# A change to a kernel

A Trainium2 kernel in Tile. Each change is traced through the code before it is run; then its result is given, and at the end why.

## The inputs

From the reference program:

~~~python
kernel_name = 'mk_decoder_postln_d1_seqx_r8_1e11f3'
~~~

The reference program's inputs, by name, type and shape:

~~~text
x: float32 [32, 64, 256]
ctx_512: float32 [32, 64, 64]
L0_attn_memory: float32 [256, 128]
L0_attn_Wq: float32 [1024, 256]
L0_attn_Wk: float32 [1024, 128]
L0_attn_Wv: float32 [1024, 128]
L0_attn_Wo: float32 [256, 1024]
L0_attn_log_beta: float32 [8]
L0_attn_g_state: float32 [256]
L0_attn_b_state: float32 [256]
L0_attn_g_mem: float32 [128]
L0_attn_b_mem: float32 [128]
L0_xattn_Wq: float32 [2048, 256]
L0_xattn_w_kc_q: float32 [16, 128, 192]
L0_xattn_w_kc_kv: float32 [16, 128, 64]
L0_xattn_W_qr: float32 [16, 192, 64]
L0_xattn_W_kr: float32 [16, 64, 64]
L0_xattn_Wo: float32 [256, 2048]
L0_ffn_weight: float32 [256, 256]
L0_ffn_scale_weight: float32 [256]
L0_ffn_bias: float32 [256]
~~~

## The kernel

This version passes the check below.

~~~python
from contextlib import ExitStack
import numpy as np
import concourse.bass as bass
import concourse.tile as tile
from concourse import mybir
from concourse.masks import make_identity
from concourse._compat import with_exitstack
F32 = mybir.dt.float32
AF = mybir.ActivationFunctionType
ALU = mybir.AluOpType
AX = mybir.AxisListType
PSUM = bass.MemoryType.PSUM
P = 128
NT = 2048
D = 256
NPAIR = NT // (2 * P)
H = 8
N = 256
MD = 128
STEPS = 3
NEWTON = 7
XG = 8
DC = 64
EPS = 1e-5
TOP = 8
NS = D + H
SLACK = 1e-3
STREAMS = 3
GUESS = (-0.472, 2.806)
@with_exitstack
def decoder_kernel(ctx: ExitStack, tc: tile.TileContext, t: dict, out: bass.AP):
    nc = tc.nc
    const = ctx.enter_context(tc.tile_pool(name="const", bufs=1))
    ps_s = ctx.enter_context(tc.tile_pool(name="ps_s", bufs=3, space=PSUM))
    ps_t = ctx.enter_context(tc.tile_pool(name="ps_t", bufs=2, space=PSUM))
    ps_m = ctx.enter_context(tc.tile_pool(name="ps_m", bufs=2, space=PSUM))
    ps_o = ctx.enter_context(tc.tile_pool(name="ps_o", bufs=1, space=PSUM))
    nc.scalar.add_instruction(
        mybir.InstLoadActFuncSet(
            name=nc.get_next_instruction_name(), engine=mybir.EngineType.Activation, ins=[], outs=[], act_func_set_id=6
        )
    )
    ident = const.tile([P, P], F32, name="ident")
    make_identity(nc, ident)
    eps = const.tile([P, 1], F32, name="eps")
    nc.gpsimd.memset(eps, EPS)
    one = const.tile([P, 1], F32, name="one")
    nc.gpsimd.memset(one, 1.0)
    first = const.tile([P, 2 * H, TOP], F32, name="first")
    nc.gpsimd.memset(first, 1.0)
    nc.gpsimd.memset(first[:, :, 0:1], 0.0)
    inv_k = const.tile([P, 1, TOP], F32, name="inv_k")
    rsq_k = const.tile([P, 1, TOP], F32, name="rsq_k")
    for k in range(TOP):
        nc.gpsimd.memset(inv_k[:, :, k : k + 1], 1.0 / (k + 1))
        nc.gpsimd.memset(rsq_k[:, :, k : k + 1], float(1.0 / np.sqrt(k + 1)))
    WK = const.tile([P, 2, H, N], F32, name="WK")
    VK = const.tile([P, 2, H, N], F32, name="VK")
    VO = const.tile([P, 2, H, NS], F32, name="VO")
    B = const.tile([P, 2, XG * P], F32, name="B")
    C = const.tile([P, XG, D], F32, name="C")
    fw = const.tile([P, 2, D], F32, name="fw")
    fb = const.tile([P, D], F32, name="fb")
    gb = const.tile([P, 2, 2], F32, name="gb")
    kvr = const.tile([P, NT // P, DC], F32, name="kvr")
    sums = const.tile([P, NPAIR, STEPS, 2, H], F32, name="sums")
    small = ctx.enter_context(tc.tile_pool(name="small", bufs=4))
    def ln_apply(dst, x2, n):
        st = small.tile([P, 2, 6], F32, tag="ln_st", name="ln_st")
        mv = small.tile([P, 2, 2], F32, tag="ln_mv", name="ln_mv")
        rs = small.tile([P, 2], F32, tag="ln_rs", name="ln_rs")
        tt = small.tile([P, 2], F32, tag="ln_tt", name="ln_tt")
        for j in range(n):
            nc.vector.bn_stats(st[:, j, :], x2[:, j, :])
            nc.vector.bn_aggr(mv[:, j, :], st[:, j, :])
        var = mv[:, 0:n, 1]
        rs, tt = rs[:, 0:n], tt[:, 0:n]
        nc.scalar.activation(rs, var, AF.Ln, bias=eps)
        nc.scalar.activation(rs, rs, AF.Exp, scale=-0.5)
        nc.vector.scalar_tensor_tensor(tt, var, EPS, rs, ALU.add, ALU.mult)
        nc.vector.scalar_tensor_tensor(tt, tt, -0.5, rs, ALU.mult, ALU.mult)
        nc.vector.scalar_tensor_tensor(rs, tt, 1.5, rs, ALU.add, ALU.mult)
        for j in range(n):
            nc.vector.tensor_scalar(
                dst[:, j, :], x2[:, j, :], mv[:, j, 0:1], rs[:, j : j + 1], ALU.subtract, ALU.mult
            )
    with tc.tile_pool(name="aprep", bufs=1) as ap1, tc.tile_pool(name="aload", bufs=3) as ap3:
        mem = ap1.tile([P, 2, MD], F32, name="mem")
        nc.sync.dma_start(mem, t["memory"].rearrange("(c p) d -> p c d", p=P))
        gbm = ap1.tile([P, 2], F32, name="gbm")
        nc.sync.dma_start(gbm[:, 0:1], t["g_mem"].rearrange("(p o) -> p o", o=1))
        nc.sync.dma_start(gbm[:, 1:2], t["b_mem"].rearrange("(p o) -> p o", o=1))
        hb = ap1.tile([P, H], F32, name="hb")
        nc.sync.dma_start(hb, t["log_beta"].partition_broadcast(P))
        for c in range(2):
            nc.scalar.dma_start(gb[:, c, 0:1], t["g_state"][c * P : (c + 1) * P].rearrange("(p o) -> p o", o=1))
            nc.scalar.dma_start(gb[:, c, 1:2], t["b_state"][c * P : (c + 1) * P].rearrange("(p o) -> p o", o=1))
        nc.scalar.activation(hb, hb, AF.Exp)
        nc.vector.tensor_scalar_mul(hb, hb, 0.5)
        mz = ap1.tile([P, 2, MD], F32, name="mz")
        ln_apply(mz, mem, 2)
        mnT = ap1.tile([P, N], F32, name="mnT")
        pt = ps_t.tile([P, 4, P], F32, tag="pt", name="pt_mem")
        for c in range(2):
            nc.tensor.transpose(pt[:, c, :], mz[:, c, :], ident)
        nc.vector.tensor_scalar(
            mnT, pt[:, 0:2, :].rearrange("p c n -> p (c n)"), gbm[:, 0:1], gbm[:, 1:2], ALU.mult, ALU.add
        )
        nc.gpsimd.memset(VO[:, :, :, D:NS], 0.0)
        for h in range(H):
            nc.gpsimd.memset(VO[:, :, h, D + h : D + h + 1], 1.0)
            wqv = ap3.tile([P, D + MD], F32, tag="wqv", name=f"wqv{h}")
            wk = ap3.tile([P, MD], F32, tag="wk", name=f"wk{h}")
            wo = ap3.tile([P, D], F32, tag="wo", name=f"wo{h}")
            rows = slice(h * P, (h + 1) * P)
            nc.sync.dma_start(wqv[:, 0:D], t["Wq"][rows, :])
            nc.sync.dma_start(wk, t["Wk"][rows, :])
            nc.sync.dma_start(wqv[:, D : D + MD], t["Wv"][rows, :])
            nc.sync.dma_start(wo, t["WoT"][rows, :])
            pg = ps_s.tile([P, 512], F32, tag="ps", name=f"pg{h}")
            nc.tensor.matmul(pg[:, 0 : D + MD], wk, wqv, start=True, stop=True)
            gp = ap3.tile([P, D + MD], F32, tag="gp", name=f"gp{h}")
            nc.scalar.copy(gp, pg[:, 0 : D + MD])
            pr = ps_m.tile([P, 512], F32, tag="pm", name=f"pr{h}")
            nc.tensor.matmul(pr[:, 0:N], gp[:, D : D + MD], mnT, start=True, stop=True)
            nc.tensor.matmul(pr[:, N : N + D], wqv[:, D : D + MD], wo, start=True, stop=True)
            ru = ap3.tile([P, N + D], F32, tag="ru", name=f"ru{h}")
            nc.scalar.activation(ru[:, 0:N], pr[:, 0:N], AF.Copy, scale=hb[:, h : h + 1])
            nc.scalar.copy(ru[:, N : N + D], pr[:, N : N + D])
            pk = ps_s.tile([P, 2, N], F32, tag="ps", name=f"pk{h}")
            for c in range(2):
                nc.tensor.matmul(pk[:, c, :], gp[:, c * P : (c + 1) * P], mnT, start=True, stop=True)
            nc.vector.tensor_scalar_mul(WK[:, :, h, :], pk, hb[:, h : h + 1])
            for c in range(2):
                last = small.tile([P, 1], F32, tag="last", name="last")
                pv = ps_m.tile([P, 512], F32, tag="pm", name=f"pv{h}_{c}")
                nc.tensor.matmul(pv, mnT[:, c * P : (c + 1) * P], ru, start=True, stop=True)
                nc.scalar.activation(last, pv[:, N - 1 : N], AF.Identity, scale=-1.0, bias=one)
                nc.vector.tensor_scalar(VK[:, c, h, :], pv[:, 0:N], last, None, ALU.add)
                nc.scalar.copy(VO[:, c, h, 0:D], pv[:, N : N + D])
        cs = ap1.tile([P, 2, DC], F32, tag="cs", name="cs")
        kv = ap1.tile([P, NT // P, DC], F32, tag="kv", name="kv")
        nc.gpsimd.dma_start(cs, t["rope"])
        nc.gpsimd.dma_start(kv, t["kv"].rearrange("(i p) d -> p i d", p=P))
        nc.gpsimd.dma_start(fw, t["fwT"].rearrange("(c p) o -> p c o", p=P))
        fs = ap1.tile([P, D], F32, name="fs")
        nc.gpsimd.dma_start(fs, t["fscale"].partition_broadcast(P))
        nc.gpsimd.dma_start(fb, t["fbias"].partition_broadcast(P))
        for c in range(2):
            nc.gpsimd.tensor_mul(fw[:, c, :], fw[:, c, :], fs)
        half = DC // 2
        wide = [P, NT // P, half]
        rot = ap1.tile([P, NT // P, DC], F32, tag="rot", name="rot")
        for a, b in ((0, half), (half, 0)):
            nc.gpsimd.tensor_mul(
                rot[:, :, a : a + half],
                kv[:, :, b : b + half],
                cs[:, 1:2, a : a + half].to_broadcast(wide),
            )
        nc.gpsimd.tensor_mul(kvr, kv, cs[:, 0:1, :].to_broadcast([P, NT // P, DC]))
        nc.gpsimd.tensor_add(kvr, kvr, rot)
    xload = ctx.enter_context(tc.tile_pool(name="xload", bufs=1))
    xp = ctx.enter_context(tc.tile_pool(name="xp", bufs=STREAMS + 1))
    wk2 = ctx.enter_context(tc.tile_pool(name="wk2", bufs=2))
    c4 = ctx.enter_context(tc.tile_pool(name="c4", bufs=4))
    sp = ctx.enter_context(tc.tile_pool(name="sp", bufs=STREAMS * H + 3))
    wp = ctx.enter_context(tc.tile_pool(name="wp", bufs=4))
    rp = ctx.enter_context(tc.tile_pool(name="rp", bufs=4))
    tp = ctx.enter_context(tc.tile_pool(name="tp", bufs=STREAMS))
    def prepare():
        for g in range(XG):
            wq = xload.tile([P, 2, D], F32, tag="xwq", name=f"xwq{g}")
            wc = xload.tile([96, 2, 2, P], F32, tag="xwc", name=f"xwc{g}")
            wr = xload.tile([64, 2, 192], F32, tag="xwr", name=f"xwr{g}")
            wkr = xload.tile([64, 2, DC], F32, tag="xwkr", name=f"xwkr{g}")
            wkv = xload.tile([P, 2, DC], F32, tag="xwkv", name=f"xwkv{g}")
            wo = xload.tile([P, 2, D], F32, tag="xwo", name=f"xwo{g}")
            rows = slice(g * 2 * P, (g + 1) * 2 * P)
            nc.sync.dma_start(wr, t["W_qrT"][g])
            nc.sync.dma_start(wkr, t["W_krT"][g])
            nc.sync.dma_start(wc, t["w_kc_qT"][g])
            nc.sync.dma_start(wq, t["xWq"][rows, :].rearrange("(h k) i -> k h i", k=P))
            nc.sync.dma_start(wkv, t["w_kc_kv"][2 * g : 2 * g + 2].rearrange("h k d -> k h d"))
            nc.sync.dma_start(wo, t["xWoT"][rows, :].rearrange("(h k) o -> k h o", k=P))
            pe = ps_m.tile([P, 512], F32, tag="pm", name=f"pe{g}")
            for h in range(2):
                for c in range(2):
                    at = (2 * h + c) * DC
                    nc.tensor.matmul(
                        pe[0:96, at : at + DC], wr[:, h, c * 96 : (c + 1) * 96], wkr[:, h, :], start=True, stop=True
                    )
            e_sb = xload.tile([96, 4, DC], F32, tag="xe", name=f"xe{g}")
            nc.scalar.copy(e_sb, pe[0:96, 0 : 4 * DC].rearrange("p (a d) -> p a d", d=DC))
            pf = ps_m.tile([P, 512], F32, tag="pm", name=f"pf{g}")
            for h in range(2):
                for c in range(2):
                    nc.tensor.matmul(
                        pf[:, h * DC : (h + 1) * DC], wc[:, h, c, :], e_sb[:, 2 * h + c, :], start=(c == 0), stop=(c == 1)
                    )
            f_sb = xload.tile([P, 2, DC], F32, tag="xf", name=f"xf{g}")
            nc.scalar.copy(f_sb, pf[:, 0 : 2 * DC].rearrange("p (a d) -> p a d", d=DC))
            pb = ps_m.tile([P, 512], F32, tag="pm", name=f"pb{g}")
            for c in range(2):
                for h in range(2):
                    at = (2 * c + h) * DC
                    nc.tensor.matmul(
                        pb[:, at : at + DC], wq[:, h, c * P : (c + 1) * P], f_sb[:, h, :], start=True, stop=True
                    )
            nc.vector.tensor_copy(
                B[:, :, g * P : (g + 1) * P], pb[:, 0 : 2 * P].rearrange("p (c d) -> p c d", d=P)
            )
            pc = ps_m.tile([P, 512], F32, tag="pm", name=f"pc{g}")
            for h in range(2):
                nc.tensor.matmul(pc[h * DC : (h + 1) * DC, 0:D], wkv[:, h, :], wo[:, h, :], start=True, stop=True)
            nc.scalar.copy(C[:, g, :], pc[:, 0:D])
            yield 8
    ROWS = 2 * H
    def row(name):
        return small.tile([P, ROWS], F32, tag=name, name=name)
    def scores(top, at, operands):
        ps = ps_s.tile([P, 2, N], F32, tag="ps", name="ps")
        for k in range(2):
            left, right = operands(k)
            for c in range(2):
                nc.tensor.matmul(ps[:, k, :], left[:, c, :], right[:, c, :], start=(c == 0), stop=(c == 1))
        s = sp.tile([P, 2, N], F32, tag="s", name="s")
        nc.scalar.copy(s, ps)
        for k in range(2):
            nc.vector.max(top[:, at + k, :], s[:, k, :])
        return s
    def guess(top):
        x1 = top[:, :, 0:1]
        y = tp.tile([P, ROWS, TOP], F32, tag="t_y", name="t_y")
        nc.vector.tensor_tensor(y, top, x1.to_broadcast([P, ROWS, TOP]), ALU.subtract)
        y2 = tp.tile([P, ROWS, TOP], F32, tag="t_y2", name="t_y2")
        nc.vector.tensor_mul(y2, y, y)
        m = tp.tile([P, ROWS, TOP], F32, tag="t_m", name="t_m")
        flat = lambda a: a.rearrange("p r k -> p (r k)")
        nc.vector.tensor_tensor_scan(flat(m), flat(first), flat(y), 0.0, ALU.mult, ALU.add)
        q = tp.tile([P, ROWS, TOP], F32, tag="t_q", name="t_q")
        nc.vector.tensor_tensor_scan(flat(q), flat(first), flat(y2), 0.0, ALU.mult, ALU.add)
        yield 0.8
        c1 = y2
        nc.vector.tensor_tensor(c1, m, inv_k.to_broadcast([P, ROWS, TOP]), ALU.mult)
        nc.vector.tensor_mul(m, m, c1)
        nc.vector.tensor_sub(m, m, q)
        nc.vector.tensor_scalar(m, m, 1.0, 1e-12, ALU.add, ALU.max)
        nc.scalar.activation(m, m, AF.Ln)
        nc.scalar.activation(m, m, AF.Exp, scale=0.5)
        yield 1.6
        nc.vector.tensor_tensor(m, m, rsq_k.to_broadcast([P, ROWS, TOP]), ALU.mult)
        nc.vector.tensor_sub(m, c1, m)
        nc.vector.tensor_tensor(m, m, y, ALU.min)
        tau = small.tile([P, ROWS, 1], F32, tag="tau8", name="tau8")
        nc.vector.tensor_reduce(tau, m, AX.X, ALU.max)
        d = row("d8")
        nc.vector.tensor_sub(d, y[:, :, TOP - 1], tau[:, :, 0])
        e = row("e8")
        nc.vector.tensor_scalar(e, d, GUESS[1], GUESS[0], ALU.mult, ALU.add)
        nc.vector.scalar_tensor_tensor(e, e, 0.0, d, ALU.max, ALU.mult)
        a = row("a0")
        nc.vector.scalar_tensor_tensor(a, tau[:, :, 0], -1.0, e, ALU.mult, ALU.subtract)
        yield 1.6
        return a
    def evaluate(s, bias, st):
        for j in range(2):
            for hp in range(H // 2):
                r = rp.tile([P, N, 2], F32, tag="r", name="r")
                for k in range(2):
                    at = j * H + 2 * hp + k
                    nc.scalar.activation(r[:, :, k], s[j][hp][:, k, :], AF.Relu, bias=bias[:, at : at + 1])
                nc.vector.bn_stats(st[:, j * (H // 2) + hp, :], r.rearrange("p n k -> p (n k)"))
                yield 0.8
    def norm(st):
        mean, m2 = st[:, :, 1:5:3], st[:, :, 2:6:3]
        f = small.tile([P, ROWS // 2, 2], F32, tag="f", name="f")
        nc.vector.scalar_tensor_tensor(f, mean, float(N), mean, ALU.mult, ALU.mult)
        nc.vector.tensor_add(f, f, m2)
        return mean, f
    def pairs(a):
        return a.rearrange("p (a k) -> p a k", k=2)
    def slope(mean, f, a):
        g = row("g")
        nc.vector.tensor_mul(pairs(g), mean, pairs(a))
        nc.vector.reciprocal(g, g)
        nc.vector.tensor_mul(pairs(g), f, pairs(g))
        lf = row("lf")
        nc.scalar.activation(pairs(lf), f, AF.Ln)
        e = row("e")
        nc.vector.scalar_tensor_tensor(e, lf, -1.0 / (2 * N), g, ALU.mult, ALU.mult)
        return g, e
    def threshold(s, top):
        x1 = top[:, :, 0]
        a = yield from guess(top)
        b = row("b")
        nc.vector.tensor_sub(b, a, x1)
        st = small.tile([P, ROWS // 2, 6], F32, tag="st", name="st")
        yield from evaluate(s, b, st)
        mean, f = norm(st)
        g0, e0 = slope(mean, f, a)
        yield 0.7
        ex = row("ex")
        nc.scalar.activation(ex, e0, AF.Exp)
        a1 = row("a1")
        nc.vector.tensor_mul(a1, a, ex)
        b = row("b")
        nc.vector.tensor_sub(b, a1, x1)
        w = row("w")
        nc.vector.scalar_tensor_tensor(w, e0, 1e-20, g0, ALU.add, ALU.mult)
        nc.vector.reciprocal(w, w)
        yield 0.7
        st = small.tile([P, ROWS // 2, 6], F32, tag="st", name="st")
        yield from evaluate(s, b, st)
        mean, f = norm(st)
        g1, e1 = slope(mean, f, a1)
        yield 0.7
        c = row("c")
        nc.vector.tensor_sub(c, g0, g1)
        nc.vector.tensor_mul(c, c, w)
        nc.vector.scalar_tensor_tensor(c, c, 0.5, e1, ALU.mult, ALU.mult)
        nc.vector.tensor_scalar(c, c, 0.5, -0.5, ALU.min, ALU.max)
        nc.vector.scalar_tensor_tensor(c, c, 1.0, e1, ALU.subtract, ALU.mult)
        h = row("h")
        nc.vector.scalar_tensor_tensor(h, c, 0.5, c, ALU.mult, ALU.mult)
        nc.vector.tensor_sub(h, h, c)
        nc.vector.scalar_tensor_tensor(h, h, 1.0, a1, ALU.add, ALU.mult)
        b = row("b")
        nc.vector.tensor_sub(b, h, x1)
        yield 1.4
        return b
    def threshold_long(s, top):
        x1 = top[:, :, 0]
        b = row("b")
        nc.vector.tensor_scalar(b, x1, -1.0, 1.0, ALU.mult, ALU.add)
        for it in range(NEWTON):
            st = small.tile([P, ROWS // 2, 6], F32, tag="st", name="st")
            yield from evaluate(s, b, st)
            mean, f = norm(st)
            d = row("d")
            rm = row("rm")
            nc.vector.reciprocal(pairs(rm), mean)
            if it == NEWTON - 1:
                nc.vector.tensor_scalar(pairs(d), f, 1.0, 0.5, ALU.subtract, ALU.mult)
            else:
                nc.scalar.activation(pairs(d), f, AF.Ln)
                nc.scalar.activation(d, d, AF.Exp, scale=0.5)
                nc.vector.tensor_sub(pairs(d), f, pairs(d))
            nc.vector.scalar_tensor_tensor(d, d, -1.0 / N, rm, ALU.mult, ALU.mult)
            new = row("b")
            nc.vector.tensor_add(new, b, d)
            b = new
            yield 1.0
        return b
    def weights(s, b, at):
        wT = wp.tile([P, 2, 2, P], F32, tag="wT", name="wT")
        for k in range(2):
            nc.vector.tensor_scalar(s[:, k, :], s[:, k, :], b[:, at + k : at + k + 1], 0.0, ALU.add, ALU.max)
        pt = ps_t.tile([P, 4, P], F32, tag="pt", name="pt_w")
        for k in range(2):
            for c in range(2):
                nc.tensor.transpose(pt[:, 2 * k + c, :], s[:, k, c * P : (c + 1) * P], ident)
        nc.scalar.activation(wT.rearrange("p h c n -> p (h c) n"), pt, AF.Square)
        return wT
    def transpose_pair(x2, name):
        pt = ps_t.tile([P, 4, P], F32, tag="pt", name=name)
        for c in range(2):
            for j in range(2):
                nc.tensor.transpose(pt[:, 2 * c + j, :], x2[:, j, c * P : (c + 1) * P], ident)
        return pt.rearrange("p (c j) n -> p c (j n)", c=2)
    def cross_tile(i, j, xT, y):
        kvd = wk2.tile([P, 2, DC], F32, tag="kvd", name="kvd")
        nc.gpsimd.tensor_copy(kvd, kvr[:, i : i + 1, :].to_broadcast([P, 2, DC]))
        bd = wk2.tile([P, 2, P], F32, tag="bd", name="bd")
        nc.gpsimd.memset(bd, 0.0)
        pt = ps_t.tile([P, 4, P], F32, tag="pt", name="pt_kv")
        nc.tensor.transpose(pt[:, 0, :], kvd.rearrange("p a d -> p (a d)"), ident)
        for a in range(2):
            rows = slice(a * DC, (a + 1) * DC)
            nc.vector.tensor_copy(bd[rows, :, rows], pt[rows, 0, :].rearrange("p (b l) -> p b l", b=2))
        pt = ps_t.tile([P, 4, P], F32, tag="pt", name="pt_bd")
        for b in range(2):
            nc.tensor.transpose(pt[:, b, :], bd[:, b, :], ident)
        kvbd = wk2.tile([P, 2, P], F32, tag="kvbd", name="kvbd")
        nc.scalar.copy(kvbd, pt[:, 0:2, :])
        yT = c4.tile([P, XG, P], F32, tag="c4", name="yT")
        for g in range(2):
            ps = ps_m.tile([P, 4, P], F32, tag="pm", name="py")
            for k in range(4):
                at = (4 * g + k) * P
                for c in range(2):
                    nc.tensor.matmul(
                        ps[:, k, :], B[:, c, at : at + P], xT[:, c, j * P : (j + 1) * P], start=(c == 0), stop=(c == 1)
                    )
            nc.scalar.copy(yT[:, 4 * g : 4 * g + 4, :], ps)
        e = c4.tile([P, 2 * XG, DC], F32, tag="c4", name="e")
        for g in range(2):
            ps = ps_m.tile([P, 4, P], F32, tag="pm", name="px")
            for k in range(4):
                for b in range(2):
                    rows = slice(b * DC, (b + 1) * DC)
                    nc.tensor.matmul(
                        ps[rows, k, :],
                        yT[:, 4 * g + k, rows],
                        bd[:, b, :],
                        start=True,
                        stop=True,
                    )
            psv = ps.rearrange("p k (h l) -> p (k h) l", h=2)
            mx = small.tile([P, 8, 1], F32, tag="xmx", name="xmx")
            nc.vector.tensor_reduce(mx, psv, AX.X, ALU.max)
            nc.vector.tensor_tensor(e[:, 8 * g : 8 * g + 8, :], psv, mx.to_broadcast([P, 8, DC]), ALU.subtract)
        nc.scalar.activation(e, e, AF.Exp)
        sm = small.tile([P, 2 * XG, 1], F32, tag="xsm", name="xsm")
        nc.vector.tensor_reduce(sm, e, AX.X, ALU.add)
        nc.vector.reciprocal(sm, sm)
        nc.gpsimd.tensor_mul(e, e, sm.to_broadcast([P, 2 * XG, DC]))
        yield 6
        ef = e.rearrange("p h l -> p (h l)")
        eT = c4.tile([P, XG, P], F32, tag="c4", name="eT")
        for g in range(2):
            pt = ps_t.tile([P, 4, P], F32, tag="pt", name="pt_e")
            for k in range(4):
                at = (4 * g + k) * P
                nc.tensor.transpose(pt[:, k, :], ef[:, at : at + P], ident)
            nc.scalar.copy(eT[:, 4 * g : 4 * g + 4, :], pt)
        cT = c4.tile([P, XG, P], F32, tag="c4", name="cT")
        for b in range(2):
            cols = slice(b * DC, (b + 1) * DC)
            pc = ps_m.tile([P, XG, DC], F32, tag="pm", name="pctx")
            nc.tensor.matmul(pc, kvbd[:, b, :], eT[:, :, cols], start=True, stop=True)
            nc.vector.tensor_copy(cT[:, :, cols], pc)
        po = ps_m.tile([P, D], F32, tag="pm", name="po_x")
        for g in range(XG):
            nc.tensor.matmul(po, cT[:, g, :], C[:, g, :], start=(g == 0), stop=(g == XG - 1))
        nc.vector.tensor_add(y[:, j, :], po, y[:, j, :])
        yield 6
    xv = t["x"].rearrange("(q j p) d -> q p j d", j=2, p=P)
    ov = out.rearrange("(q j p) d -> q p j d", j=2, p=P)
    HP = H // 2
    ITEMS = [(j, hp) for j in range(2) for hp in range(HP)]
    def pair(q, find):
        y = xp.tile([P, 2, D], F32, tag="x", name=f"x{q}")
        nc.sync.dma_start(y, xv[q])
        z = wk2.tile([P, 2, D], F32, tag="z", name=f"z{q}")
        ln_apply(z, y, 2)
        pt = transpose_pair(z, f"pt_z{q}")
        zT = wk2.tile([P, 2, 2 * P], F32, tag="xT", name=f"zT{q}")
        for c in range(2):
            nc.vector.tensor_scalar(zT[:, c, :], pt[:, c, :], gb[:, c, 0:1], gb[:, c, 1:2], ALU.mult, ALU.add)
        yield 4
        s = [[None] * HP, [None] * HP]
        top = tp.tile([P, ROWS, TOP], F32, tag="top", name="top")
        for j, hp in ITEMS:
            s[j][hp] = scores(
                top, j * H + 2 * hp, lambda k: (zT[:, :, j * P : (j + 1) * P], WK[:, :, 2 * hp + k, :])
            )
            yield 1.8
        for step in range(STEPS):
            b = yield from find(s, top)
            top = tp.tile([P, ROWS, TOP], F32, tag="top", name="top")
            ready = []
            po = None
            for n in range(len(ITEMS) + 1):
                if n < len(ITEMS):
                    j, hp = ITEMS[n]
                    ready.append(weights(s[j][hp], b, j * H + 2 * hp))
                if n == 0:
                    continue
                j, hp = ITEMS[n - 1]
                wT = ready.pop(0)
                if step < STEPS - 1:
                    s[j][hp] = scores(top, j * H + 2 * hp, lambda k: (wT[:, k], VK[:, :, 2 * hp + k, :]))
                    nc.gpsimd.tensor_copy(sums[:, q, step, j, 2 * hp : 2 * hp + 2], s[j][hp][:, :, N - 1])
                else:
                    if hp == 0:
                        po = ps_o.tile([P, NS], F32, tag="po", name="po_a")
                    for k in range(2):
                        for c in range(2):
                            nc.tensor.matmul(
                                po,
                                wT[:, k, c, :],
                                VO[:, c, 2 * hp + k, :],
                                start=(hp == 0 and k == 0 and c == 0),
                                stop=(hp == HP - 1 and k == 1 and c == 1),
                            )
                    if hp == HP - 1:
                        nc.vector.tensor_add(y[:, j, :], po[:, 0:D], y[:, j, :])
                        nc.vector.tensor_copy(sums[:, q, step, j, :], po[:, D:NS])
                yield 2.2
        ln_apply(y, y, 2)
        yield 2
        pt = transpose_pair(y, f"pt_x1{q}")
        xT = wk2.tile([P, 2, 2 * P], F32, tag="xT", name=f"x1T{q}")
        nc.scalar.copy(xT, pt)
        yield 2
        for j in range(2):
            yield from cross_tile(2 * q + j, j, xT, y)
        ln_apply(y, y, 2)
        yield 2
        pt = transpose_pair(y, f"pt_x2{q}")
        xT = wk2.tile([P, 2, 2 * P], F32, tag="xT", name=f"x2T{q}")
        nc.scalar.copy(xT, pt)
        for j in range(2):
            nc.gpsimd.tensor_add(y[:, j, :], y[:, j, :], fb)
            po = ps_m.tile([P, D], F32, tag="pm", name="po_f")
            for c in range(2):
                nc.tensor.matmul(po, xT[:, c, j * P : (j + 1) * P], fw[:, c, :], start=(c == 0), stop=(c == 1))
            nc.vector.tensor_add(y[:, j, :], po, y[:, j, :])
        o = wk2.tile([P, 2, D], F32, tag="z", name=f"o{q}")
        ln_apply(o, y, 2)
        nc.sync.dma_start(ov[q], o)
        yield 4
    def run(find, others):
        queue = list(range(NPAIR))
        running = [[18.0 * i, i, pair(queue.pop(0), find)] for i in range(STREAMS)]
        running += [[0.0, STREAMS + i, g] for i, g in enumerate(others)]
        while running:
            turn = min(running)
            try:
                turn[0] += next(turn[2])
            except StopIteration:
                if queue and turn[1] < STREAMS:
                    turn[2] = pair(queue.pop(0), find)
                else:
                    running.remove(turn)
    run(threshold, [prepare()])
    flat = sums.rearrange("p q s j h -> p (q s j h)")
    far = tp.tile([P, NPAIR * STEPS * ROWS], F32, tag="far", name="far", bufs=1)
    good = small.tile([P, 1], F32, tag="good", name="good")
    nc.vector.tensor_scalar(far, flat, 1.0 - SLACK, None, ALU.is_ge)
    nc.vector.scalar_tensor_tensor(far, flat, 1.0 + SLACK, far, ALU.is_le, ALU.mult)
    nc.vector.tensor_reduce(good, far, AX.X, ALU.add)
    pn = ps_m.tile([1, 1], F32, tag="pm", name="pn")
    nc.tensor.matmul(pn, good, one, start=True, stop=True)
    off = small.tile([1, 1], mybir.dt.int32, tag="off", name="off")
    nc.vector.tensor_scalar(off, pn, P * NPAIR * STEPS * ROWS - 0.5, None, ALU.is_le)
    again = nc.values_load(off[0:1, 0:1], min_val=0, max_val=1, skip_runtime_bounds_check_because="a comparison's result")
    with tc.If(again > 0):
        run(threshold_long, [])
def _arrays(a):
    f = np.ascontiguousarray
    xg = XG
    inv = (1.0 / np.float32(10000.0) ** (np.arange(0, DC, 2, dtype=np.float32) / np.float32(DC))).astype(np.float32)
    ang = np.arange(64, dtype=np.float32)[:, None] * inv[None, :]
    cos = np.repeat(np.cos(ang), 2, axis=-1)
    sin = np.repeat(np.sin(ang), 2, axis=-1)
    sin = np.concatenate([-sin[:, : DC // 2], sin[:, DC // 2 :]], axis=-1)
    rope = np.tile(np.stack([cos, sin], axis=1), (2, 1, 1)).astype(np.float32)
    return {
        "x": f(a["x"]).reshape(NT, D),
        "kv": f(a["ctx_512"]).reshape(NT, DC),
        "memory": f(a["L0_attn_memory"]),
        "Wq": f(a["L0_attn_Wq"]),
        "Wk": f(a["L0_attn_Wk"]),
        "Wv": f(a["L0_attn_Wv"]),
        "WoT": f(a["L0_attn_Wo"].T),
        "log_beta": f(a["L0_attn_log_beta"]),
        "g_state": f(a["L0_attn_g_state"]),
        "b_state": f(a["L0_attn_b_state"]),
        "g_mem": f(a["L0_attn_g_mem"]),
        "b_mem": f(a["L0_attn_b_mem"]),
        "xWq": f(a["L0_xattn_Wq"]),
        "w_kc_qT": f(a["L0_xattn_w_kc_q"].reshape(xg, 2, P, 2, 96).transpose(0, 4, 1, 3, 2)),
        "w_kc_kv": f(a["L0_xattn_w_kc_kv"]),
        "W_qrT": f(a["L0_xattn_W_qr"].reshape(xg, 2, 192, DC).transpose(0, 3, 1, 2)),
        "W_krT": f(a["L0_xattn_W_kr"].reshape(xg, 2, DC, DC).transpose(0, 3, 1, 2)),
        "xWoT": f(a["L0_xattn_Wo"].T),
        "fwT": f(a["L0_ffn_weight"].T),
        "fscale": f(a["L0_ffn_scale_weight"]),
        "fbias": f(a["L0_ffn_bias"]),
        "rope": f(rope),
    }
def kernel(**inputs):
    import concourse.bacc as _bacc
    from concourse.bass_utils import run_bass_kernel_spmd as _run
    nc = _bacc.Bacc("TRN2", target_bir_lowering=False, num_devices=1)
    arrays, args = {}, {}
    for name, a in _arrays({k: np.asarray(v) for k, v in inputs.items()}).items():
        arrays[f"in_{name}_dram"] = a
        args[name] = nc.dram_tensor(f"in_{name}_dram", a.shape, mybir.dt.from_np(a.dtype), kind="ExternalInput").ap()
    out = nc.dram_tensor("out_0_dram", (NT, D), F32, kind="ExternalOutput").ap()
    with tile.TileContext(nc) as tc:
        decoder_kernel(tc, args, out)
    r = _run(nc, [arrays], core_ids=[0])
    return np.asarray(r.results[0]["out_0_dram"]).reshape(32, 64, D)
~~~

## The check

Each version is built for the chip and then run in the instruction-level simulator with its race detector on. The run must end, and the outputs must be finite and agree with the reference within bounds. A version can fail by a data race, a semaphore race, a deadlock, NaN or inf, wrong values, a read of memory that it has not written, or a refusal by the build. The simulator fills memory that was never written with NaN and refuses most reads of bytes that still belong to an earlier tile. Tile gives a tile its slot at its first write; tiles of one tag take their slots in the order in which the code first writes them, while other ready work may be reordered; a deadlock over slots is found when the kernel is built.

## Change 1, to the kernel above

~~~diff
--- before.py
+++ after.py
@@ -18,7 +18,7 @@
 N = 256
 MD = 128
 STEPS = 3
-NEWTON = 7
+NEWTON = 10
 XG = 8
 DC = 64
 EPS = 1e-5
@@ -26,6 +26,8 @@
 NS = D + H
 SLACK = 1e-3
 STREAMS = 3
+OFFSET = 60.0
+SPREAD = 1.0
 GUESS = (-0.472, 2.806)
 @with_exitstack
 def decoder_kernel(ctx: ExitStack, tc: tile.TileContext, t: dict, out: bass.AP):
@@ -160,9 +162,9 @@
         nc.gpsimd.tensor_mul(kvr, kv, cs[:, 0:1, :].to_broadcast([P, NT // P, DC]))
         nc.gpsimd.tensor_add(kvr, kvr, rot)
     xload = ctx.enter_context(tc.tile_pool(name="xload", bufs=1))
-    xp = ctx.enter_context(tc.tile_pool(name="xp", bufs=STREAMS + 1))
+    xp = ctx.enter_context(tc.tile_pool(name="xp", bufs=STREAMS + 3))
     wk2 = ctx.enter_context(tc.tile_pool(name="wk2", bufs=2))
-    c4 = ctx.enter_context(tc.tile_pool(name="c4", bufs=4))
+    c4 = ctx.enter_context(tc.tile_pool(name="c4", bufs=3))
     sp = ctx.enter_context(tc.tile_pool(name="sp", bufs=STREAMS * H + 3))
     wp = ctx.enter_context(tc.tile_pool(name="wp", bufs=4))
     rp = ctx.enter_context(tc.tile_pool(name="rp", bufs=4))
@@ -438,7 +440,7 @@
     ov = out.rearrange("(q j p) d -> q p j d", j=2, p=P)
     HP = H // 2
     ITEMS = [(j, hp) for j in range(2) for hp in range(HP)]
-    def pair(q, find):
+    def pair(q, find, after):
         y = xp.tile([P, 2, D], F32, tag="x", name=f"x{q}")
         nc.sync.dma_start(y, xv[q])
         z = wk2.tile([P, 2, D], F32, tag="z", name=f"z{q}")
@@ -487,6 +489,8 @@
                         nc.vector.tensor_add(y[:, j, :], po[:, 0:D], y[:, j, :])
                         nc.vector.tensor_copy(sums[:, q, step, j, :], po[:, D:NS])
                 yield 2.2
+        after.append(rest(q, y))
+    def rest(q, y):
         ln_apply(y, y, 2)
         yield 2
         pt = transpose_pair(y, f"pt_x1{q}")
@@ -510,20 +514,28 @@
         ln_apply(o, y, 2)
         nc.sync.dma_start(ov[q], o)
         yield 4
-    def run(find, others):
+    def run(find, other):
         queue = list(range(NPAIR))
-        running = [[18.0 * i, i, pair(queue.pop(0), find)] for i in range(STREAMS)]
-        running += [[0.0, STREAMS + i, g] for i, g in enumerate(others)]
-        while running:
-            turn = min(running)
+        done = []
+        now = [OFFSET * i for i in range(STREAMS)] + [0.0]
+        work = [pair(queue.pop(0), find, done) for i in range(STREAMS)] + [other]
+        while True:
+            i = min((t, i) for i, t in enumerate(now) if work[i])[1] if any(work) else None
+            if i is None:
+                break
             try:
-                turn[0] += next(turn[2])
+                took = next(work[i])
+                if i == STREAMS and not (other and work[i] is other):
+                    took *= SPREAD / (1 + len(done)) if any(work[:STREAMS]) else 1.0
+                now[i] += took
             except StopIteration:
-                if queue and turn[1] < STREAMS:
-                    turn[2] = pair(queue.pop(0), find)
-                else:
-                    running.remove(turn)
-    run(threshold, [prepare()])
+                work[i] = None
+                if i < STREAMS and queue:
+                    work[i] = pair(queue.pop(0), find, done)
+            if work[STREAMS] is None and done:
+                work[STREAMS] = done.pop(0)
+                now[STREAMS] = max(now[STREAMS], now[i])
+    run(threshold, prepare())
     flat = sums.rearrange("p q s j h -> p (q s j h)")
     far = tp.tile([P, NPAIR * STEPS * ROWS], F32, tag="far", name="far", bufs=1)
     good = small.tile([P, 1], F32, tag="good", name="good")
@@ -536,7 +548,7 @@
     nc.vector.tensor_scalar(off, pn, P * NPAIR * STEPS * ROWS - 0.5, None, ALU.is_le)
     again = nc.values_load(off[0:1, 0:1], min_val=0, max_val=1, skip_runtime_bounds_check_because="a comparison's result")
     with tc.If(again > 0):
-        run(threshold_long, [])
+        run(threshold_long, None)
 def _arrays(a):
     f = np.ascontiguousarray
     xg = XG
~~~

### Trace

1. The diff, hunk by hunk.
 - `NEWTON` goes from 7 to 10: three more trips in `threshold_long`.
 - `OFFSET`, `SPREAD`: new host constants.
 - `xp` bufs go from 4 to 6 (tag "x"). `c4` bufs go from 4 to 3 (tags yT, e, eT, cT as one tag).
 - `pair` takes `after`. Everything from the first `ln_apply(y, y, 2)` after the steps moves into `rest(q, y)`, appended to `after`.
 - `run` keeps three pair lanes and one lane for `prepare`, then for `rest` generators one at a time. Starts are 0, 60, 120.
 - Both calls pass a generator or None.

2. Space. A c4 tile is 8·128·4 = 4096 B per partition; one fewer gives −4096. An x tile is 2·256·4 = 2048 B; two more gives +4096. Net 0 bytes.

3. Host loop. Generators are truthy, so `if work[i]` is sound. `after.append(rest(q, y))` runs before StopIteration, so `done` is filled when the except arm is reached. The tail `if work[STREAMS] is None and done` pops on that same trip, so the last rest is not lost. With `other` None, `not (other and ...)` is True and no name is missing. Each `y` is bound through the argument. All eight rests run.

4. Host times. A pair costs 4 + 8·1.8 = 18.4, then three steps of 20.3 (4.0+6.4+0.7+0.7+6.4+0.7+1.4) + 8·2.2 = 37.9: total 132.1. A rest costs 2+2+24+2+4 = 34. Pair starts: 0, 60, 120, 132.1, 192.1, 252.1, 264.2, 324.2. `prepare` ends at 64, before rest0 at 132.1, so B and C are written before `cross_tile` reads them in code order.

5. Tag "x": can a new y precede, in code order, the release it needs? Rest0 is 132.1–166.1, rest1 192.1–226.1, rest2 252.1–277.1 (halved once rest3 queues at 264.2), rest3 277.1–311.1. At pair 6 (264.2) live y are 2,3,4,5,6 = 5 of 6. Later, pair 7 finds 4,5,6,7. Six slots cover it.

6. Tag "c4" with three slots. yT slot 0, e slot 1, eT slot 2; cT needs a release. yT's last reader is the `px` matmul, before e is complete. cT takes slot 0; the next yT takes e's slot after the `pt_e` transposes. Only one rest is open at a time, so two cross tiles never interleave.

7. Tag "xT", two slots, in wk2. zT lives [start, start+16.6]; x1T lives [rest+2, rest+16].
 - At 120/132.1: zT2 and zT3 are live when x1T0 is coded at 134.1. Is this a cycle? x1T0 needs zT2's last score, coded at 136.6. Its tags are ps, s, top. What is stuck behind x1T0 is the pt_x1 reader and `py` in tag pm. pt_kv and pt_bd do not read x1T and use the other pt slot. Pair 1's weights at 136.6 need pt and wT, also free. The score can be issued and zT2 is released.
 - At 264.2: zT5 (scores until 268.7) and x1T2 (read at 268.1) are both live when zT6 is coded. Pair 6's first score, at 268.2, precedes pair 5's last in tag ps, so the zT5 release is closed off. The x1T2 release goes through cross tile 1: kvd, bd, pt, kvbd, yT, `py`, none of which pair 6 allocates after zT6. pt_z6 holds one pt slot; the other serves pt_kv then pt_bd. Thus x1T2 is released, zT6 gets the slot, and pair 5's last score follows.

8. Tag "po", one slot. The last step's matmul chunks are coded at start+114.5 + 2.2k. Pair 2: 234.5 … 243.3 (j=1 begins), 245.5, 247.7, 249.9. Pair 3: 246.6, 248.8, … So pair 3's `po` is coded while pair 2's second one is open. Is there a cycle through wT, with four slots? At 246.6 the live ones are wT2_6, wT3_0, wT3_1 (3). At 247.7 wT2_7 takes the fourth, and item 6's matmuls into pair 2's own `po` release wT2_6. At 248.8 wT3_2 takes that slot. At 249.9 pair 2's item 7 needs no new weights; it finishes `po`, and `tensor_add` and `tensor_copy` release it. Pair 4's weights end at 246.2 and resume at 268.7, so no fifth claimant exists. It closes with the four slots. Pairs 5 and 6 repeat it 132.1 later, with pair 7 in pair 4's role (ends 378.3, before 378.7); rest4 is over at 358.2 and rest5 begins at 384.2.

9. Accumulation in `po`: only one tile owns the bank at a time, and start is set only on its first matmul. The Trainium skill's PSUM page says that two open groups in one bank and quadrant break each other through `first_mm`; the single slot keeps them apart.

10. Remaining tags. "s" has 27 slots for at most 24 held. "top", t_y, t_m have 3 for 3 pairs. g reaches 2+1 = 3, and b reaches 4 in the long path. z and o live within one chunk. All fit.

11. Second run. A long step is 10·(6.4+1.0)+17.6 = 91.6; a pair is 293.2. Starts 0, 60, 120, 293.2, 353.2, 413.2, 586.4, 646.4 are at least 60 apart; po windows (15.4 long) and zT windows never meet, and rests of 34 fit between. The slots are sufficient. Three more Newton trips keep the same final formula at `it == NEWTON - 1`, so values only converge further.

12. Values and memory. The arithmetic of each pair is unchanged; `sums` is complete after the pairs; `y` is read by rest after its adds through tile dependencies. No new operand kind appears.

13. Weighing. The riskiest places are the single `po` slot with four wT slots, closed by pair 2's item 7 being allocated before pair 3's third wT, and zT6, closed by the `B` matmuls of cross tile 1 not depending on pair 6. Both need the scheduler to take ready work past a waiting tile, which the stated rules allow. The forecast is a pass, with deadlock as the remaining risk.

Verdict before the run: it passes the check (chance of passing: 80 in 100).

### Result

The version passed the check.

## Why change 1 passed

A near version deadlocked:

~~~text
DeadlockException: Deadlock detected!
Tile x6_5379 (needed by I-5380, InstDMACopy from kernel.py::445) is waiting for a slot of tag 'x' of pool 'xp' (bufs=6); all of that tag's slots are held by x0_468, x1_1171, x2_2037, x3_2246, x4_3632, x5_5144.
Tile kvd_5996 (needed by I-5997, InstTensorCopy from kernel.py::374) is waiting for a slot of tag 'kvd' (without tag= or offset=, a tile's tag is its name) of pool 'wk2' (bufs=2); all of that tag's slots are held by kvd_5583, kvd_5647.
[cut]
~~~

From that version to this one:

~~~diff
--- before.py
+++ after.py
@@ -28,5 +28,5 @@
 STREAMS = 3
 OFFSET = 60.0
-SPREAD = 5.0
+SPREAD = 1.0
 GUESS = (-0.472, 2.806)
 @with_exitstack
@@ -515,23 +515,26 @@
         nc.sync.dma_start(ov[q], o)
         yield 4
-    def run(find, others):
+    def run(find, other):
         queue = list(range(NPAIR))
         done = []
-        running = [[OFFSET * i, i, pair(queue.pop(0), find, done), 1.0] for i in range(STREAMS)]
-        running += [[0.0, STREAMS + i, g, 1.0] for i, g in enumerate(others)]
-        made = 100
-        while running:
-            turn = min(running)
+        now = [OFFSET * i for i in range(STREAMS)] + [0.0]
+        work = [pair(queue.pop(0), find, done) for i in range(STREAMS)] + [other]
+        while True:
+            i = min((t, i) for i, t in enumerate(now) if work[i])[1] if any(work) else None
+            if i is None:
+                break
             try:
-                turn[0] += next(turn[2]) * turn[3]
+                took = next(work[i])
+                if i == STREAMS and not (other and work[i] is other):
+                    took *= SPREAD / (1 + len(done)) if any(work[:STREAMS]) else 1.0
+                now[i] += took
             except StopIteration:
-                if queue and turn[1] < STREAMS:
-                    turn[2] = pair(queue.pop(0), find, done)
-                else:
-                    running.remove(turn)
-            while done:
-                running.append([turn[0], made, done.pop(), SPREAD])
-                made += 1
-    run(threshold, [prepare()])
+                work[i] = None
+                if i < STREAMS and queue:
+                    work[i] = pair(queue.pop(0), find, done)
+            if work[STREAMS] is None and done:
+                work[STREAMS] = done.pop(0)
+                now[STREAMS] = max(now[STREAMS], now[i])
+    run(threshold, prepare())
     flat = sums.rearrange("p q s j h -> p (q s j h)")
     far = tp.tile([P, NPAIR * STEPS * ROWS], F32, tag="far", name="far", bufs=1)
@@ -546,5 +549,5 @@
     again = nc.values_load(off[0:1, 0:1], min_val=0, max_val=1, skip_runtime_bounds_check_because="a comparison's result")
     with tc.If(again > 0):
-        run(threshold_long, [])
+        run(threshold_long, None)
 def _arrays(a):
     f = np.ascontiguousarray
~~~

The risk is a `y` tile waiting for a slot that only later-coded work can free. `x` has six slots (`bufs=STREAMS + 3`). When pair 6 starts at host time 264.2, rest0 and rest1 have ended (166.1, 226.1) and only y2 to y5 are held, so `x6` is the fifth. What keeps this is `SPREAD = 1.0`: a rest takes at most 34 units. `if work[STREAMS] is None and done:` with `done.pop(0)` also runs one rest at a time, oldest first; at this spread the `x` count at 264.2 would be the same with a lane for each rest.

The near version appended every rest as its own lane at `SPREAD` 5.0, so a rest took 170. Rest0 ran from 132.1 to 302.1, and at 264.2 x0 to x5 were all held, exactly the message's list. Likely cycle: `x6` needs x0's release. x0's last reader is `ln_apply(o, y, 2)`, coded at 282.1. That writes `o0` in tag "z", behind z6, and z6 is computed from `x6`. Rest0's `ln_apply(y, y, 2)`, coded at 272.1, already stands behind pair 6's `ln_apply` in tag "ln_st". Tile's in-order first writes within a tag close the loop. The `kvd` wait, held by two cross tiles, is likely a consequence; the message is cut.

On a chip. No chip run of this version is shown, and a pass in the simulator leaves that open.

The trace in hindsight. The forecast was right. Step 5 decided it: five of six `x` slots at 264.2, four at 324.2, both confirmed on recount. Steps 6 and 7 cover the neighbouring risk, one cross tile at a time. Step 7 leaves out x2T, which also uses tag "xT": for rest2 it is coded at 275.1, after zT5's last score at 268.7, so a slot is free. Step 5 does not say why six tiles already held when `x6` is first written would be fatal, namely that pair 6's tiles, which depend on `x6`, stand ahead of rest0's in shared tags such as "ln_st" and "z". The build settles the doubts over `po`, `wT` and zT6, in the long path too, since it is built inside `tc.If`. That the extra `NEWTON` trips only converge further is a guess; whether that branch executed is not shown.

To carry over. When a tail is split off and scheduled separately, count by host time how many tiles of each tag are live when the next is first written, and, where they hold all the slots, check that the release of at least one of them is not coded behind, in a shared tag, a tile that depends on the new one.
